# A change to a kernel

A Trainium2 kernel in raw Bass. Each change is traced through the code before it is run; then its result is given, and at the end why.

## The inputs

From the reference program:

~~~python
kernel_name = 'mk_hybrid_d1_jaxref_r8_0e676f'
~~~

The reference program's inputs, by name, type and shape:

~~~text
L0_attn_a_hidden_states: float32 [16, 256, 128]
L0_attn_a_in_proj_w: float32 [4864, 128]
L0_attn_a_in_proj_b: float32 [4864]
L0_attn_a_conv_w: float32 [2304, 4]
L0_attn_a_dt_bias: float32 [32]
L0_attn_a_A_log: float32 [32]
L0_attn_a_L: float32 [32, 15]
L0_attn_a_D: float32 [32]
L0_attn_a_norm_w: float32 [2048]
L0_attn_a_out_proj_w: float32 [128, 2048]
L0_attn_a_out_proj_b: float32 [128]
L0_attn_b_gate_W: float32 [1152, 128]
L0_attn_b_value_W: float32 [128, 128]
L0_attn_b_gamma: float32 [128]
L0_attn_b_beta: float32 [128]
L0_ffn_Wq: float32 [128, 128]
L0_ffn_bq: float32 [128]
L0_ffn_Wk: float32 [128, 128]
L0_ffn_bk: float32 [128]
L0_ffn_Wv: float32 [128, 128]
L0_ffn_bv: float32 [128]
L0_ffn_Wo: float32 [128, 128]
L0_ffn_bo: float32 [128]
L0_ffn_gW: float32 [128, 8]
L0_ffn_gb: float32 [8]
L0_ffn_W1: float32 [8, 128, 256]
L0_ffn_b1: float32 [8, 256]
L0_ffn_W2: float32 [8, 256, 128]
L0_ffn_b2: float32 [8, 128]
L0_ffn_ln1_g: float32 [128]
L0_ffn_ln1_b: float32 [128]
L0_ffn_ln2_g: float32 [128]
L0_ffn_ln2_b: float32 [128]
~~~

## The kernel

This version passes the check below. Parts that the changes do not touch are left out, as marked.

~~~python
import numpy as np
import concourse.bass as bass
from concourse import mybir
from concourse.alu_op_type import AluOpType as ALU
from contextlib import ExitStack
F32 = mybir.dt.float32
BF16 = mybir.dt.bfloat16
ACT = mybir.ActivationFunctionType
AX = mybir.AxisListType
P = 128
BATCH, T, HID = 16, 256, 128
NT = T // P
H, HD, NS, NLV_W, KCONV = 32, 64, 128, 15, 4
DIM = H * HD
NF = DIM // P
CONV = DIM + 2 * NS
NLV = T.bit_length() - 1
QT = 32
NQ = P // QT
NODES = QT - 1
LOW = QT.bit_length() - 1
HG = 8
NSML = H * (1 + NLV + 1)
OFF_MASK, OFF_NODE = 0, QT
NHI = 3
OFF_HIGH, OFF_TOP = 3 * H, 3 * H + 3 * NHI * NT
R_LOW, R_HIGH = QT + 3 * NODES, OFF_TOP + 3
NH, AD, FF, NE = 16, 8, 256, 8
SLOTROWS = 96
ROW_MAX = 9 * AD
SHIFTS = (-32, -16, -4, -1, 1, 4, 16, 32)
NG = len(SHIFTS) + 1
MAXSH = max(SHIFTS)
EPS = 1e-5
NEG = -1e30
UNITS = [(t, hg) for t in range(NT) for hg in range(H // HG)]
NU = len(UNITS)
N2 = NF // 2
PTS = 5
XS = 6
ATTS = 4
def bc(ap, axis, n):
    dims = [list(d) for d in ap.ap]
    dims.insert(axis, [0, n])
    return bass.AP(tensor=ap.tensor, offset=ap.offset, ap=dims)
def dram(ap, offset, dims):
    return bass.AP(tensor=ap.tensor, offset=ap.offset + offset, ap=dims)
def node_row(k, j):
    return sum(QT >> (i + 1) for i in range(k)) + j
def high_row(t, node):
    return OFF_HIGH + 3 * (NHI * t + node)
def shape_constants():
    c = {}
    c["ident"] = np.eye(P, dtype=np.float32)
    c["tri"] = np.triu(np.ones((P, P), np.float32))
    low = np.zeros((P, NQ, P), np.float32)
# ... lines 57 to 76 left out
    before = np.zeros((P, NE, NE), np.float32)
# ... lines 78 to 81 left out
PERIOD = """
# ... lines 83 to 111 left out
START = """
"""
SILU_SET = ("silu", "zact", "mix")
EXP_SET = {"gates": (2, 3, 4), "wexp": range(NU), "exps": range(NH // 4), "tail": (5,), "outp": (1,)}
def hop_words(text):
    for word in text.split():
        name, rest = word.split(".")
        step, n = rest.split("+")
        yield name[:-1], int(name[-1]), int(step), int(n)
def order():
    period = list(hop_words(PERIOD))
    runs = [(what, lay, n, step) for what, lay, step, n in hop_words(START) if n < BATCH]
# ... lines 124 to 128 left out
    for what, lay, n, step in runs:
# ... lines 130 to 135 left out
def banks_of(what, lay, n, k):
    if what == "gates":
        return 0, (0, 1, 2, 0, 1, 0, 0)[k]
    if what == "place":
        return 0, 1
    if what in ("conv", "zgate"):
        return 0, 2
    if what in ("qk", "xt"):
        return 0, 1
    if what == "weigh":
        return 0, 2 * (1 + UNITS[k][0])
    if what == "sum":
        return 0, 1
    if what == "ssq":
        return 0, int(k == 0)
    if what == "outp":
        return 0, int(k == 0)
    if what == "experts":
        return 1, int(k < 2)
    if what in ("up", "down"):
        return 1, 2 if what == "up" else 1
    if what == "mix":
        return 1, (0, 2)[k] if k < 2 else int(k <= NG + 2 - 1) if k < NG + 2 else int(k == NG + 2)
    return 1, {"fn": (0, 1), "q": (1, 1), "v": (1,), "smax": (4,) * 4, "maxt": (1,), "es": (4,) * 4,
               "ep": (1,) * 4, "tail": (2, 1, 1, 0, 1, 1, 0)}.get(what, (0,) * 9)[k]
def build(nc, d, out):
    hops = order()
    bank_at, nth, uses, seen_hops = {}, {}, [0] * 8, {}
    turn = [0, 0]
    for hop in hops:
        ring, n = banks_of(*hop)
        for j in range(n):
            b = 4 * ring + turn[ring] % 4
            bank_at[hop, j] = (b, uses[b])
            turn[ring] += 1
            uses[b] += 1
        key = (hop[0], hop[3])
# ... lines 173 to 175 left out
    with ctx:
        def sb(name, shape, dt=F32):
            return ctx.enter_context(nc.sbuf_tensor(name, shape, dt))
        def sem(name):
            return ctx.enter_context(nc.semaphore(name))
# ... lines 181 to 183 left out
        consts = gates_consts
        def load(name, shape, src, dt=F32):
            t = sb("c_" + name, shape, dt)
            consts.append((t[tuple(slice(None) for _ in shape)], src))
            return t
        def row_bc(ap, n):
            return dram(ap, 0, [[0, P], [1, n]])
# ... lines 191 to 194 left out
        ident = load("ident", [P, P], d["ident"])
        tri = load("tri", [P, P], d["tri"])
        head_ind = load("head_ind", [P, H], d["head_ind"])
        consts = conv_consts
        b_in = load("b_in", [P, 2 * NF + 2], d["in_b_cols"])
        conv_w = load("conv_w", [P, NF + 2, KCONV], d["conv_cols"])
        consts = in_consts
        w_in = load("w_in", [P, DIM + CONV], d["in_wT"])
        d_skip = load("d_skip", [P, H], row_bc(d["D"], H))
        consts = rest_consts
        w_out = load("w_out", [P, NF, HID], d["out_wT"])
        norm_w = load("norm_w", [P, NF], d["norm_cols"])
        b_out = load("b_out", [P, HID], row_bc(d["out_b"], HID))
        before = load("before", [P, NE * NE], d["before"])
        w_q, w_k, w_v, w_o = (load(n, [P, P], d[n]) for n in ("Wq", "Wk", "Wv", "Wo"))
        b_q, b_k = (load(n, [P, 1], d[n]) for n in ("bq", "bk"))
        b_v, b_o, ln1_g, ln1_b, ln2_g, ln2_b, mix_g, mix_b = (
            load(n, [P, HID], row_bc(d[n], HID))
            for n in ("bv", "bo", "ln1_g", "ln1_b", "ln2_g", "ln2_b", "gamma", "beta"))
        w_gate = load("w_gate", [P, NE], d["gW"])
        b_gate = load("b_gate", [P, NE], row_bc(d["gb"], NE))
        w_1 = load("w_1", [P, NE, FF], d["W1"])
        b_1 = load("b_1", [P, NE * FF // P], d["b1_cols"])
        w_2 = load("w_2", [P, NE * FF // P, HID], d["W2"])
        b_2 = load("b_2", [NE, HID], d["b2"])
        w_mix = load("w_mix", [P, NG * HID], d["gate_WT"])
        w_val = load("w_val", [P, HID], d["value_WT"])
        x_b = [sb(f"x_{i}", [P, NT, HID]) for i in range(XS)]
        xn_a = sb("xn_a", [P, NT, HID])
        xnT_a = sb("xnT_a", [P, T])
        SPL = sb("SPL", [P, NT, NSML])
        Z = sb("Z", [P, NF, T])
        at = 3 * NT * NSML + 3 * NT * H
        work = sb("work", [P, at + NT * 3 * NLV * H // 2])
        U, W1t, W2t = (work[:, k * NT * NSML:(k + 1) * NT * NSML].rearrange("p (i c) -> p i c", i=NT) for k in range(3))
        CL = W1t[:, :, 0:NLV * H].rearrange("p i (l h) -> p i l h", h=H)
        at = 3 * NT * NSML
        g_t, gr, ln_dt = (work[:, at + k * NT * H:at + (k + 1) * NT * H].rearrange("p (i h) -> p i h", i=NT)
                          for k in range(3))
        at += 3 * NT * H
        c_parts = work[:, at:at + NT * 3 * NLV * H // 2].bitcast(BF16).rearrange("p (i a c) -> p i a c", i=NT, a=3)
        xs_b = [work[:, (3 + 2 * k) * T:(5 + 2 * k) * T].rearrange("p (k t) -> p k t", k=2) for k in range(3)]
        bc_pair = work[:, 9 * T:11 * T].rearrange("p (k t) -> p k t", k=2)
# ... lines 238 to 245 left out
        X = sb("X", [P, NT, DIM])
# ... lines 247 to 259 left out
        eps_col = sb("eps_col", [P, 1])
        src_b = [sb(f"src{i}", [P, NT, HID]) for i in range(2)]
        srcT_b = [sb(f"srcT{i}", [P, T]) for i in range(2)]
        qkf = sb("qkf", [P, 2, T])
        qparts = sb("qparts", [P, 3, T], BF16)
        q_stack = sb("q_stack", [SLOTROWS, NH, T], BF16)
        k_stack = sb("k_stack", [SLOTROWS, NH, T], BF16)
        V9 = sb("V9", [P, NT, NH, 32])
        nmax = sb("nmax", [P, NT, NH])
        nmax_bf = sb("nmax_bf", [P, NT, NH], BF16)
        maxT = sb("maxT", [NH, T], BF16)
        pt_b = [sb(f"pt{i}", [P, 2, T]) for i in range(PTS)]
        O_sb = sb("O_sb", [P, 4, T])
        rden = sb("rden", [P, NT, NH])
        attnT = sb("attnT", [P, T])
        x1_b = [sb(f"x1_{i}", [P, NT, HID]) for i in range(2)]
        x1T_b = [sb(f"x1T_{i}", [P, T]) for i in range(2)]
        gate_l = sb("gate_l", [P, NT, NE])
        gate_e = sb("gate_e", [P, NT, NE])
        gate_s = sb("gate_s", [P, NT])
        w_e_b = [sb(f"w_e{i}", [P, NT, NE]) for i in range(2)]
        w_eT = sb("w_eT", [NE, T])
        hid_b = [[sb(f"hid{i}_{k}", [P, 2, T]) for k in range(2)] for i in range(2)]
        xs_first, bc_first = [hid_b[0][0], hid_b[0][1], hid_b[1][0]], hid_b[1][1]
        ff_b = [sb(f"ff{i}", [P, NT, HID]) for i in range(2)]
        gate_gq = [[f[:, :, :].rearrange("p i c -> p (i c)")[:, k * NT * NE * NE:(k + 1) * NT * NE * NE].rearrange(
            "p (i a b) -> p i a b", i=NT, a=NE) for k in range(2)] for f in ff_b]
        o_flat = O_sb[:, :, :].rearrange("p g t -> p (g t)")
        v_ext, mix_acc = o_flat[:, 0:T + 2 * MAXSH], o_flat[:, 2 * T:3 * T]
        st_a, mv_a, rs_a = sb("lnst_a", [P, NT, 6]), sb("lnmv_a", [P, NT, 2]), sb("lnrs_a", [P, NT])
        st_b = [sb(f"lnst{i}", [P, NT, 6]) for i in range(4)]
        mv_b = [sb(f"lnmv{i}", [P, NT, 2]) for i in range(4)]
        rs_b = [sb(f"lnrs{i}", [P, NT]) for i in range(4)]
        var_eps = sb("var_eps", [P, NT])
        neg_half = sb("neg_half", [P, NT])
        ps = [ctx.enter_context(nc.psum_tensor(f"ps{'AB'[i // 4]}{i % 4}", [P, 512], F32)) for i in range(8)]
        lvl_scr = nc.dram_tensor("lvl_scr", [3, NLV, T, H], BF16)[:, :, :, :]
        qk_scrd = [nc.dram_tensor(f"qk_scr{i}", [NH, ROW_MAX, T], BF16)[:, :, :] for i in range(2)]
        filled = [sem(f"filled{i}") for i in range(8)]
        drained = [sem(f"drained{i}") for i in range(8)]
# ... lines 300 to 324 left out
        def bank(hop, j=0):
            b, u = bank_at[hop, j]
            return ps[b], b, u
        def full(hop, j=0):
            b, u = bank_at[hop, j]
            return filled[b], u + 1
        def empty(hop, j=0):
            b, u = bank_at[hop, j]
            return drained[b], u + 1
        roots = {}
        for hop in hops:
# ... lines 336 to 338 left out
        for hop in hops:
# ... lines 340 to 342 left out
        for hop in hops:
# ... lines 344 to 348 left out
        def attn_hop(what, k, u):
            return attn_order[what, k][u]
        attn_order = {}
        for hop in hops:
            attn_order.setdefault((hop[0], hop[3]), []).append(hop)
        def tile_index(n, t, hg, s):
            return 17 * n + sum(1 + t_ for t_, _ in UNITS[:UNITS.index((t, hg))]) + s
        def att_free(a):
            n, i = divmod(a, 17)
            if i < 12:
                u = next(k for k in range(NU) if tile_index(0, *UNITS[k], UNITS[k][0]) >= i)
                return full(("sum", 0, n, u))
            if i < 15:
                return sq_done, 3 * n + (i - 12) + 1
            return full(("ssq", 0, n, 0)) if i == 15 else (ms_ready, n + 1)
        def pt_free(a):
            u, i = divmod(a, 16)
            g = i // 4
            return full(attn_hop("ep", g, u))
        class Own:
            def __init__(self, s):
                self.s, self.n = s, 0
            def step(self):
                self.n += 1
                return self.s, 1
            def now(self):
                return self.s, self.n
# ... lines 376 to 393 left out
        NLOADS = len(lvl_loads)
        def conv_tiles(k):
            return [NF, NF + 1] if k == 0 else [2 * k - 2, 2 * k - 1]
        def tap_count(n, c):
            return (NF + 2) * n + (c + 3 if c < NF else c - NF + 1)
        def silu_count(n, f2):
            return (N2 + 1) * n + (f2 + 2)
        def conv_pair(n, f2):
            if n == 0:
                return bc_first if f2 < 0 else xs_first[f2 % 3]
            return bc_pair if f2 < 0 else xs_b[f2 % 3]
# ... lines 405 to 463 left out
        def _(e):
            e.wait_ge(gates_loaded, 16 * len(gates_consts))
            for hop in hops:
                what, lay, n, k = hop
                if what == "gates" and k == 1:
# ... lines 469 to 472 left out
                    e.transpose(t[:, 0:P], xn_a[:, 0, :], ident[:, :])
                    e.transpose(t[:, P:T], xn_a[:, 1, :], ident[:, :]).then_inc(filled[b], 1)
                elif what == "gates" and k == 2:
                    e.wait_ge(*empty(("gates", 0, n, 1)))
# ... lines 477 to 592 left out
                elif what == "outp" and k < NT:
# ... lines 594 to 602 left out
                    if k == 1:
# ... lines 604 to 608 left out
                        e.matmul(ts[:, T + 1:T + 2], ssq[:, P:T], share[:, :], start=True, stop=True,
                                 skip_group_check=True).then_inc(ms_ready, 1)
                elif what == "fn" and k == 1:
                    t, b, u = bank(hop)
# ... lines 613 to 615 left out
                    e.transpose(t[:, 0:P], src_b[lay][:, 0, :], ident[:, :])
                    e.transpose(t[:, P:T], src_b[lay][:, 1, :], ident[:, :]).then_inc(filled[b], 1)
                elif what == "q":
                    t, b, u = bank(hop)
# ... lines 620 to 687 left out
                elif what == "tail" and k == 1:
# ... lines 689 to 692 left out
                    e.transpose(t[:, 0:P], ff_b[lay][:, 0, :], ident[:, :])
                    e.transpose(t[:, P:T], ff_b[lay][:, 1, :], ident[:, :]).then_inc(filled[b], 1)
                elif what == "tail" and k == 2:
                    t, b, u = bank(hop)
# ... lines 697 to 701 left out
                elif what == "tail" and k == 4:
                    t, b, u = bank(hop)
                    e.wait_ge(x1_ready, nth[hop] + 1)
                    if u:
                        e.wait_ge(drained[b], u)
                    e.transpose(t[:, 0:P], x1_b[lay][:, 0, :], ident[:, :])
                    e.transpose(t[:, P:T], x1_b[lay][:, 1, :], ident[:, :]).then_inc(filled[b], 1)
                elif what == "tail" and k == 5:
                    t, b, u = bank(hop)
                    e.wait_ge(*empty(("tail", lay, n, 4)))
                    if u:
                        e.wait_ge(drained[b], u)
                    e.matmul(t[:, 0:NE], x1T_b[lay][:, 0:P], w_gate[:, :], start=True, stop=True)
                    e.matmul(t[:, NE:2 * NE], x1T_b[lay][:, P:T], w_gate[:, :], start=True, stop=True).then_inc(filled[b], 1)
                elif what == "experts" and k == 0:
                    t, b, u = bank(hop)
                    e.wait_ge(we_ready, nth[hop] + 1)
                    if u:
                        e.wait_ge(drained[b], u)
                    e.transpose(t[0:NE, 0:P], w_e_b[lay][:, 0, :], ident[:, :])
                    e.transpose(t[0:NE, P:T], w_e_b[lay][:, 1, :], ident[:, :]).then_inc(filled[b], 1)
                elif what == "experts" and k == 1:
                    t, b, u = bank(hop)
                    e.wait_ge(*empty(("experts", lay, n, 0)))
                    if u:
                        e.wait_ge(drained[b], u)
                    e.matmul(t[:, 0:P], w_eT[:, 0:P], b_2[:, :], start=True, stop=True)
                    e.matmul(t[:, P:T], w_eT[:, P:T], b_2[:, :], start=True, stop=True).then_inc(filled[b], 1)
                elif what == "up":
                    for j in range(2):
                        t, b, u = bank(hop, j)
                        if u:
                            e.wait_ge(drained[b], u)
                        e.matmul(t[:, 0:T], w_1[:, k, j * P:(j + 1) * P], x1T_b[lay][:, :],
                                 start=True, stop=True).then_inc(filled[b], 1)
                elif what == "down":
                    t, b, u = bank(hop)
                    hb = hid_b[lay][k % 2]
                    e.wait_ge(*empty(("up", lay, n, k), 1))
                    if u:
                        e.wait_ge(drained[b], u)
                    for i in range(NT):
                        for j in range(2):
                            m = e.matmul(t[:, i * P:(i + 1) * P], hb[:, j, i * P:(i + 1) * P], w_2[:, 2 * k + j, :],
                                         start=(j == 0), stop=(j == 1))
                    m.then_inc(filled[b], 1)
                elif what == "mix" and k == 1:
# ... lines 749 to 752 left out
                    e.transpose(t[:, 0:P], src_b[1][:, 0, :], ident[:, :])
                    e.transpose(t[:, P:T], src_b[1][:, 1, :], ident[:, :]).then_inc(filled[b], 1)
                    t, b, u = bank(hop, 1)
                    e.wait_ge(*empty(hop, 0))
# ... lines 757 to 765 left out
                elif what == "mix" and k == NG + 2:
# ... lines 767 to 770 left out
                    e.transpose(t[:, 0:P], mix_acc[:, 0:P], ident[:, :])
                    e.transpose(t[:, P:T], mix_acc[:, P:T], ident[:, :]).then_inc(filled[b], 1)
        @block.scalar
        def _(e):
# ... lines 775 to 779 left out
            for hop in hops:
# ... lines 781 to 785 left out
                elif what == "gates" and k == 1:
                    t, b, u = bank(hop)
                    e.wait_ge(filled[b], u + 1)
                    e.activation(xnT_a[:, :], t[:, 0:T], ACT.Copy).then_inc(drained[b], 1)
                elif what == "gates" and k == 2:
                    e.wait_ge(*empty(hop, 0))
# ... lines 792 to 795 left out
                elif what == "gates" and k == 3:
                    e.wait_ge(w_ready, n + 1)
                    e.activation(SPL[:, :, :], W2t[:, :, :], ACT.Ln).then_inc(ln_ready, 1)
                    if n == 0:
                        e.wait_ge(setup_loaded, 32)
                        e.activation(low_sel[:, :, :].rearrange("p q s -> p (q s)"), zf[:, 0:NQ * P], ACT.Copy).then_inc(*own.step())
                        for i in range(3):
                            e.activation(high_sel[i][:, :], zf[:, (NQ + i) * P:(NQ + i + 1) * P], ACT.Copy).then_inc(*own.step())
                        e.activation(ident_bf[:, :], ident[:, :], ACT.Copy).then_inc(act_setup, 1)
                elif what == "gates" and k == 4:
                    e.wait_ge(cl_in, n + 1)
# ... lines 807 to 823 left out
                elif what == "qkc":
                    t, b, u = bank(("qk", 0, n, 0))
                    e.wait_ge(filled[b], u + 1)
                    e.activation(QK_all[:, :], t[:, 0:3 * P + NT], ACT.Copy).then_inc(drained[b], 1)
                elif what == "ocopy":
                    t, b, u = bank(("ep", lay, n, k))
                    e.wait_ge(filled[b], u + 1)
                    e.activation(O_sb[:, k, :], t[:, 0:T], ACT.Copy).then_inc(drained[b], 1)
                elif what == "silu":
                    e.wait_ge(conv_done, silu_count(n, k - 1))
# ... lines 834 to 842 left out
                elif what == "xcopy":
                    t, b, u = bank(("xt", 0, n, k))
                    e.wait_ge(filled[b], u + 1)
                    e.activation(X[:, :, k * 2 * P:(k + 1) * 2 * P], t[:, :].rearrange("p (i c) -> p i c", i=NT),
                                 ACT.Copy).then_inc(drained[b], 1)
                elif what == "wexp":
                    tt, hg = UNITS[k]
# ... lines 850 to 860 left out
                elif what == "ssq":
# ... lines 862 to 867 left out
                    if k == 3:
# ... lines 869 to 871 left out
                        ssq = att_b[(a + 1) % ATTS][:, 0:2, :].rearrange("p a t -> p (a t)")
                        e.activation(ssq, t[:, 0:T], ACT.Copy).then_inc(ssq_ready, 1)
                elif what == "outp" and k == 1:
                    t, b, u = bank(("ssq", 0, n, 0))
# ... lines 876 to 879 left out
                elif what == "fn" and k == 1:
                    t, b, u = bank(hop)
                    e.wait_ge(filled[b], u + 1)
                    e.activation(srcT_b[lay][:, :], t[:, 0:T], ACT.Copy).then_inc(drained[b], 1)
                elif what == "q":
                    t, b, u = bank(hop)
# ... lines 886 to 891 left out
                elif what == "maxt":
# ... lines 893 to 895 left out
                    e.wait_ge(filled[b], u + 1)
                    e.activation(maxT[:, :], t[:, :].bitcast(BF16)[0:NH, 0:T], ACT.Copy).then_inc(drained[b], 1)
                elif what == "exps":
                    for j in range(4):
# ... lines 900 to 902 left out
                            e.wait_ge(*pt_free(a - PTS))
                        e.wait_ge(filled[b], u + 1)
                        e.activation(pt_b[a % PTS][:, :, :].rearrange("p h q -> p (h q)"), t[:, :], ACT.Exp,
                                     scale=float(AD) ** -0.5).then_inc(drained[b], 1)
                elif what == "tail" and k == 1:
                    t, b, u = bank(hop)
                    e.wait_ge(filled[b], u + 1)
                    e.activation(attnT[:, :], t[:, 0:T], ACT.Copy).then_inc(drained[b], 1)
                elif what == "tail" and k == 4:
                    t, b, u = bank(hop)
                    e.wait_ge(filled[b], u + 1)
                    e.activation(x1T_b[lay][:, :], t[:, 0:T], ACT.Copy).then_inc(drained[b], 1)
                elif what == "tail" and k == 5:
                    e.wait_ge(gate_in, nth[hop] + 1)
                    e.activation(gate_e[:, :, :], gate_l[:, :, :], ACT.Exp).then_inc(gate_exp, 1)
                elif what == "experts" and k == 0:
                    t, b, u = bank(hop)
                    e.wait_ge(filled[b], u + 1)
                    e.activation(w_eT[:, :], t[0:NE, 0:T], ACT.Copy).then_inc(drained[b], 1)
                elif what == "relu":
                    if k >= 2:
                        e.wait_ge(*full(("down", lay, n, k - 2)))
                    for j in range(2):
                        t, b, u = bank(("up", lay, n, k), j)
                        e.wait_ge(filled[b], u + 1)
                        e.activation(hid_b[lay][k % 2][:, j, :], t[:, 0:T], ACT.Relu,
                                     bias=b_1[:, 2 * k + j:2 * k + j + 1]).then_inc(drained[b], 1)
                elif what == "mix" and k == 1:
                    t, b, u = bank(hop, 0)
                    e.wait_ge(filled[b], u + 1)
                    e.activation(srcT_b[1][:, :], t[:, 0:T], ACT.Copy).then_inc(drained[b], 1)
                    t, b, u = bank(hop, 1)
                    if n:
                        e.wait_ge(mix_prod, NG * n)
                    e.wait_ge(filled[b], u + 1)
                    e.activation(v_ext[:, MAXSH:MAXSH + T], t[:, 0:T], ACT.Copy, scale=0.5)
                    e.activation(v_ext[:, 0:MAXSH], t[:, T - MAXSH:T], ACT.Copy, scale=0.5)
                    e.activation(v_ext[:, MAXSH + T:], t[:, 0:MAXSH], ACT.Copy, scale=0.5).then_inc(drained[b], 1)
                elif what == "mix" and 2 <= k < NG + 2:
                    t, b, u = bank(hop)
# ... lines 943 to 947 left out
                elif what == "mix" and k == NG + 2:
# ... lines 949 to 951 left out
                    e.wait_ge(filled[b], u + 1)
                    e.activation(ff_b[0][:, :, :].rearrange("p i c -> p (i c)"), t[:, 0:T], ACT.Copy).then_inc(drained[b], 1)
        @block.vector
        def _(e):
            own = Own(dve_step)
            def stats_of(x, st, mv):
                for i in range(NT):
                    e.bn_stats(st[:, i, :], x[:, i, :]).then_inc(*own.step())
                e.wait_ge(*own.now())
                e.bn_aggr(mv[:, 0, :], st[:, 0, :]).then_inc(*own.step())
                return e.bn_aggr(mv[:, 1, :], st[:, 1, :])
            def normalise(y, x, mv, rs):
                for i in range(NT):
                    m = e.scalar_tensor_tensor(out=y[:, i, :], in0=x[:, i, :], scalar=mv[:, i, 0:1], in1=bc(rs[:, i], 1, HID),
                                               op0=ALU.subtract, op1=ALU.mult)
                    if i < NT - 1:
                        m.then_inc(*own.step())
                return m
            def ln_slot(what, lay):
                return (3 if lay else 2) if what == "experts" else 2 if what == "mix" else lay
# ... lines 972 to 975 left out
            e.wait_ge(gates_loaded, 16 * len(gates_consts))
            e.tensor_tensor(b_small[:, 0:H], b_small[:, 0:H], dt_bias[:, :], ALU.add).then_inc(*own.step())
            e.tensor_tensor(b_small[:, H:], b_small[:, H:], lvl_scale[:, :], ALU.mult).then_inc(*own.step())
            e.tensor_tensor(w_small[:, H:], w_small[:, H:], lvl_scale[:, :], ALU.mult).then_inc(*own.step())
# ... lines 980 to 982 left out
            for hop in hops:
# ... lines 984 to 991 left out
                elif what == "gates" and k == 2:
                    for i in range(NT):
# ... lines 994 to 998 left out
                        e.wait_ge(filled[b], u + 1)
                        e.tensor_tensor(U[:, i, :], t[:, 0:NSML], b_small[:, :], ALU.add).then_inc(drained[b], 1)
                    if n == 0:
                        e.wait_ge(conv_loaded, 16 * len(conv_consts))
# ... lines 1003 to 1014 left out
                elif what == "gates" and k == 3:
                    e.wait_ge(e_ready, n + 1)
                    e.scalar_tensor_tensor(out=W2t[:, :, :], in0=W1t[:, :, :], scalar=1.0, in1=W1t[:, :, :],
                                           op0=ALU.add, op1=ALU.max).then_inc(w_ready, 1)
                    e.wait_ge(w_ready, n + 1)
                    e.scalar_tensor_tensor(out=W1t[:, :, :], in0=W2t[:, :, :], scalar=-1.0, in1=W1t[:, :, :],
                                           op0=ALU.add, op1=ALU.subtract).then_inc(*own.step())
                    e.wait_ge(*own.now())
                    e.scalar_tensor_tensor(out=U[:, :, :], in0=U[:, :, :], scalar=0.0, in1=W1t[:, :, :],
                                           op0=ALU.max, op1=ALU.subtract).then_inc(*own.step())
                elif what == "gates" and k == 4:
                    e.wait_ge(ln_ready, n + 1)
                    e.wait_ge(*own.now())
                    e.tensor_tensor(SPL[:, :, :], SPL[:, :, :], U[:, :, :], ALU.add).then_inc(*own.step())
                    e.wait_ge(*own.now())
                    e.tensor_tensor(g_t[:, :, :], SPL[:, :, 0:H], bc(neg_a[:, :], 1, NT), ALU.mult).then_inc(g_ready, 1)
# ... lines 1031 to 1037 left out
                elif what == "gates" and k == 5:
                    e.wait_ge(*empty(("gates", 0, n, 4)))
                    e.wait_ge(cl_out, n + 1)
                    for i in range(NT):
                        e.tensor_tensor(CL[:, i, :, :], CL[:, i, :, :], bc(gc[:, i, :], 1, NLV), ALU.add).then_inc(cl_ready, 1)
                elif what == "gates" and k == 6:
                    e.wait_ge(cl_ready, NT * (n + 1))
# ... lines 1045 to 1063 left out
                elif what == "taps":
# ... lines 1065 to 1083 left out
                    e.wait_ge(*empty(("conv", 0, n, k), 1))
                    e.tensor_tensor(edge, edge, conv_edge[:, conv_tiles(k)[0]:conv_tiles(k)[0] + 2, :], ALU.add).then_inc(conv_done, 1)
                elif what == "coef":
                    if n == 0:
# ... lines 1088 to 1092 left out
                    e.wait_ge(*own.now())
                    e.tensor_tensor(ccoef[:, :, :], ccoef[:, :, :], bc(d_skip[:, :], 1, NT), ALU.add).then_inc(ccoef_ready, 1)
                elif what == "prod":
                    tt, hg = UNITS[k]
# ... lines 1097 to 1111 left out
                elif what == "ssq" and k == 0 and n == 0:
                    e.wait_ge(rest_loaded, 16 * len(rest_consts))
                    for f in range(NF):
                        m = e.tensor_scalar(w_out[:, f, :], w_out[:, f, :], norm_w[:, f:f + 1], None, ALU.mult)
                        m.then_inc(*(own.step() if f < NF - 1 else (dve_setup, 1)))
                elif what == "outp" and k == 2:
                    t, b, u = bank(("outp", 0, n, 0))
                    e.wait_ge(rms_ready, n + 1)
                    e.wait_ge(filled[b], u + 1)
                    e.scalar_tensor_tensor(out=osb[:, 0, :], in0=t[:, 0:P], scalar=rms[:, 0:1], in1=b_out[:, :],
                                           op0=ALU.mult, op1=ALU.add).then_inc(*own.step())
                    e.scalar_tensor_tensor(out=osb[:, 1, :], in0=t[:, P:T], scalar=rms[:, 1:2], in1=b_out[:, :],
                                           op0=ALU.mult, op1=ALU.add).then_inc(drained[b], 1)
                    e.wait_ge(*empty(("outp", 0, n, 0)))
                    e.tensor_tensor(xb[:, :, :], xb[:, :, :], osb[:, :, :], ALU.add).then_inc(*own.step())
                elif what == "fn" and k == 0:
                    if lay:
# ... lines 1129 to 1171 left out
                elif what == "tail" and k == 2:
                    t, b, u = bank(hop)
                    e.wait_ge(src_bo, bo_adds[lay, n])
                    e.wait_ge(filled[b], u + 1)
                    e.tensor_tensor(x1_b[lay][:, :, :], t[:, 0:T].rearrange("p (i c) -> p i c", c=HID), src_b[lay][:, :, :],
                                    ALU.add).then_inc(drained[b], 1)
                elif what == "tail" and k == 3:
                    x1 = x1_b[lay]
                    e.wait_ge(*empty(("tail", lay, n, 2)))
                    stats_of(x1, st_b[lay], mv_b[lay]).then_inc(var_ready, 1)
                elif what == "tail" and k == 4:
                    x1 = x1_b[lay]
                    e.wait_ge(rstd_ready, roots["tail", lay, n, 3])
                    normalise(x1, x1, mv_b[lay], rs_b[lay]).then_inc(x1_normal, 1)
                elif what == "tail" and k == 5:
                    t, b, u = bank(hop)
                    e.wait_ge(filled[b], u + 1)
                    e.tensor_tensor(gate_l[:, :, :], t[:, 0:NT * NE].rearrange("p (i n) -> p i n", n=NE),
                                    bc(b_gate[:, :], 1, NT), ALU.add).then_inc(drained[b], 1)
                    e.wait_ge(*empty(hop))
                    e.tensor_reduce(gate_s[:, :], gate_l[:, :, :], AX.X, ALU.max).then_inc(*own.step())
                    e.wait_ge(*own.now())
                    e.tensor_tensor(gate_l[:, :, :], gate_l[:, :, :], bc(gate_s[:, :], 2, NE), ALU.subtract).then_inc(gate_in, 1)
                elif what == "tail" and k == 6:
                    gate_g, gate_q = gate_gq[lay]
                    w_e = w_e_b[lay]
                    mine, other = bc(gate_l[:, :, :], 3, NE), bc(gate_l[:, :, :], 2, NE)
                    e.wait_ge(gate_in, nth[hop] + 1)
                    e.tensor_tensor(gate_q[:, :, :, :], other, mine, ALU.is_equal).then_inc(sel_cmp, 1)
                    e.tensor_tensor(gate_g[:, :, :, :], other, mine, ALU.is_gt).then_inc(sel_cmp, 1)
                    e.wait_ge(gate_exp, nth[hop] + 1)
                    e.tensor_reduce(gate_s[:, :], gate_e[:, :, :], AX.X, ALU.add).then_inc(*own.step())
                    e.wait_ge(*own.now())
                    e.reciprocal(gate_s[:, :], gate_s[:, :]).then_inc(*own.step())
                    e.wait_ge(*own.now())
                    e.tensor_tensor(gate_e[:, :, :], gate_e[:, :, :], bc(gate_s[:, :], 2, NE), ALU.mult).then_inc(*own.step())
                    e.wait_ge(sel_ready, nth[hop] + 1)
                    e.tensor_reduce(w_e[:, :, :], gate_g[:, :, :, :], AX.X, ALU.add).then_inc(*own.step())
                    e.wait_ge(*own.now())
                    e.scalar_tensor_tensor(out=w_e[:, :, :], in0=w_e[:, :, :], scalar=1.5, in1=gate_e[:, :, :],
                                           op0=ALU.is_lt, op1=ALU.mult).then_inc(we_ready, 1)
                elif what == "experts" and k == 1:
                    t, b, u = bank(hop)
                    e.wait_ge(filled[b], u + 1)
                    e.tensor_tensor(ff_b[lay][:, :, :], t[:, 0:T].rearrange("p (i c) -> p i c", c=HID), x1_b[lay][:, :, :],
                                    ALU.add).then_inc(drained[b], 1)
                elif what == "acc":
                    ff, w_e = ff_b[lay], w_e_b[lay]
                    t, b, u = bank(("down", lay, n, k))
                    e.wait_ge(*(empty(("experts", lay, n, 1)) if k == 0 else empty(("down", lay, n, k - 1))))
                    e.wait_ge(filled[b], u + 1)
                    for i in range(NT):
                        m = e.scalar_tensor_tensor(out=ff[:, i, :], in0=t[:, i * P:(i + 1) * P], scalar=w_e[:, i, k:k + 1],
                                                   in1=ff[:, i, :], op0=ALU.mult, op1=ALU.add)
                    m.then_inc(drained[b], 1)
                elif what == "experts" and k == 2:
                    e.wait_ge(*empty(("down", lay, n, NE - 1)))
                    stats_of(ff_b[lay], st_b[ln_slot(what, lay)], mv_b[ln_slot(what, lay)]).then_inc(var_ready, 1)
                elif what == "experts" and k == 3:
                    ff, s = ff_b[lay], ln_slot(what, lay)
                    e.wait_ge(rstd_ready, roots["experts", lay, n, 2])
                    normalise(ff, ff, mv_b[s], rs_b[s]).then_inc(ff_normal, 1)
                elif what == "mix" and k == 0:
                    e.wait_ge(ff_taken, ends["experts", 0, n, 3])
                    stats_of(xb, st_b[2], mv_b[2]).then_inc(var_ready, 1)
                elif what == "mix" and k == 1:
                    e.wait_ge(rstd_ready, roots["mix", lay, n, 0])
                    normalise(src_b[1], xb, mv_b[2], rs_b[2]).then_inc(mixn_ready, 1)
                elif what == "mix" and 2 <= k < NG + 2:
                    j = k - 2
                    shift = ((0,) + SHIFTS)[j]
                    th, prod = hid_b[0][j % 2][:, 0, :], (mix_acc[:, :] if j == 0 else hid_b[0][j % 2][:, 1, :])
                    if j == 0:
                        e.wait_ge(*empty(("mix", lay, n, 1), 1))
# ... lines 1246 to 1248 left out
                    e.scalar_tensor_tensor(out=prod, in0=th, scalar=1.0, in1=v_ext[:, MAXSH + shift:MAXSH + shift + T],
                                           op0=ALU.add, op1=ALU.mult).then_inc(mix_prod, 1)
                elif what == "mix" and k == NG + 2:
                    e.wait_ge(*empty(hop))
                    stats_of(ff_b[0], st_b[2], mv_b[2]).then_inc(var_ready, 1)
                elif what == "mix" and k == NG + 3:
                    ff = ff_b[0]
# ... lines 1256 to 1258 left out
        def _(e):
            own = Own(pool_step)
            def affine(y, g, b):
                e.tensor_tensor(y[:, :, :], y[:, :, :], bc(g[:, :], 1, NT), ALU.mult).then_inc(*own.step())
                e.wait_ge(*own.now())
                return e.tensor_tensor(y[:, :, :], y[:, :, :], bc(b[:, :], 1, NT), ALU.add)
            e.memset(neg_half[:, :], -0.5).then_inc(*own.step())
            e.wait_ge(*own.now())
            for hop in hops:
                what, lay, n, k = hop
                xb = x_b[n % XS]
                if hop in roots:
                    slot = 2 if what == "mix" else (3 if lay else 2) if what == "experts" else lay
                    mv, rs = (mv_a, rs_a) if what == "gates" else (mv_b[slot], rs_b[slot])
                    e.wait_ge(var_ready, roots[hop])
                    e.tensor_scalar(var_eps[:, :], mv[:, :, 1], EPS, None, ALU.add).then_inc(*own.step())
                    e.wait_ge(*own.now())
                    e.tensor_tensor(rs[:, :], var_eps[:, :], neg_half[:, :], ALU.pow).then_inc(rstd_ready, 1)
# ... lines 1277 to 1282 left out
                elif what == "gates" and k == 5 and n == 0:
                    e.wait_ge(dve_setup, 1)
                    for q in range(NQ):
                        e.tensor_copy(low_buf[0:QT, q * QT:(q + 1) * QT, :], bc(ident[0:QT, 0:QT], 2, H)).then_inc(*own.step())
                elif what == "bcp":
                    e.wait_ge(silu_done, silu_count(n, -1))
                    e.tensor_tensor(bc_prod[:, :], conv_pair(n, -1)[:, 0, :], conv_pair(n, -1)[:, 1, :], ALU.mult).then_inc(bc_product, 1)
                elif what == "gates" and k == 6:
# ... lines 1291 to 1302 left out
                    if n == 0:
                        for q in range(NQ, T // QT):
                            e.tensor_copy(low_buf[0:QT, q * QT:(q + 1) * QT, :], bc(ident[0:QT, 0:QT], 2, H)).then_inc(
                                *(own.step() if q < T // QT - 1 else (pool_setup, 1)))
                        e.memset(q_stack[:, :, :], 0.0).then_inc(*own.step())
# ... lines 1308 to 1314 left out
                elif what == "q":
# ... lines 1316 to 1329 left out
                    if k == 1:
                        e.wait_ge(rest_loaded, 16 * len(rest_consts))
                        e.wait_ge(*full(("fn", lay, n, 1)))
                        e.tensor_tensor(src_b[lay][:, :, :], src_b[lay][:, :, :], bc(b_o[:, :], 1, NT), ALU.add).then_inc(src_bo, 1)
                elif what == "tail" and k == 4:
                    e.wait_ge(x1_normal, nth[hop] + 1)
                    affine(x1_b[lay], ln1_g, ln1_b).then_inc(x1_ready, 1)
                elif what == "tail" and k == 6:
                    gate_g, gate_q = gate_gq[lay]
                    e.wait_ge(sel_cmp, 2 * (nth[hop] + 1))
                    e.tensor_tensor(gate_q[:, :, :, :], gate_q[:, :, :, :],
                                    bc(before[:, :].rearrange("p (a b) -> p a b", b=NE), 1, NT), ALU.mult).then_inc(*own.step())
                    e.wait_ge(*own.now())
                    e.tensor_tensor(gate_g[:, :, :, :], gate_g[:, :, :, :], gate_q[:, :, :, :], ALU.add).then_inc(sel_ready, 1)
                elif what == "experts" and k == 3:
                    ff = ff_b[lay]
                    e.wait_ge(ff_normal, ends[hop])
                    affine(ff, ln2_g, ln2_b).then_inc(*own.step())
                    e.wait_ge(*own.now())
                    e.tensor_tensor(xb[:, :, :], xb[:, :, :], ff[:, :, :], ALU.add).then_inc(ff_taken, 1)
                elif what == "mix" and 3 <= k < NG + 2:
                    j = k - 2
                    e.wait_ge(mix_prod, NG * n + j + 1)
                    if j > 1:
                        e.wait_ge(mix_sum, (NG - 1) * n + j - 1)
                    e.tensor_tensor(mix_acc[:, :], mix_acc[:, :], hid_b[0][j % 2][:, 1, :], ALU.add).then_inc(mix_sum, 1)
                elif what == "mix" and k == NG + 3:
                    ff = ff_b[0]
                    e.wait_ge(ff_normal, ends[hop])
                    affine(ff, mix_g, mix_b).then_inc(*own.step())
                    e.wait_ge(*own.now())
                    e.tensor_tensor(xb[:, :, :], xb[:, :, :], ff[:, :, :], ALU.add).then_inc(ff_taken, 1)
                elif what == "own":
                    tt, hg = UNITS[k]
# ... lines 1364 to 1368 left out
                    if n or k >= 2:
                        e.wait_ge(*full(("sum", 0, n, k - 2) if k >= 2 else ("sum", 0, n - 1, NU - 2 + k)))
                    e.tensor_tensor(own_b[k % 2][:, :].rearrange("p (h c) -> p h c", c=HD),
                                    X[:, tt, h0 * HD:(h0 + HG) * HD].rearrange("p (h c) -> p h c", c=HD),
                                    bc(ccoef[:, tt, h0:h0 + HG], 2, HD), ALU.mult).then_inc(own_done, 1)
def lay_out(i):
    def f(a):
        return np.ascontiguousarray(a)
    a = {k: np.asarray(v) for k, v in i.items()}
    pa, pb, pf = "L0_attn_a_", "L0_attn_b_", "L0_ffn_"
    w, b = a[pa + "in_proj_w"], a[pa + "in_proj_b"]
    n_big = DIM + CONV
    lvl_w = w[n_big + H:].reshape(H, NLV_W, HID).transpose(1, 0, 2)[:NLV + 1].reshape(-1, HID)
    lvl_b = b[n_big + H:].reshape(H, NLV_W).T[:NLV + 1].reshape(-1)
    o = {
        "x": a[pa + "hidden_states"],
        "in_wT": f(w[:n_big].T), "in_b_cols": f(b[:n_big].reshape(-1, P).T),
        "small_wT": f(np.concatenate([w[n_big:n_big + H], lvl_w]).T),
        "small_b": np.concatenate([b[n_big:n_big + H], lvl_b]),
        "dt_bias": a[pa + "dt_bias"], "A_log": a[pa + "A_log"], "D": a[pa + "D"],
        "L_lvl": f(a[pa + "L"].T[:NLV + 1]).reshape(-1),
        "conv_cols": f(a[pa + "conv_w"].reshape(-1, P, KCONV).transpose(1, 0, 2)),
        "norm_cols": f(a[pa + "norm_w"].reshape(-1, P).T),
        "out_wT": f(a[pa + "out_proj_w"].T.reshape(NF, P, HID).transpose(1, 0, 2)), "out_b": a[pa + "out_proj_b"],
        "gate_WT": f(a[pb + "gate_W"].T), "value_WT": f(a[pb + "value_W"].T),
        "gamma": a[pb + "gamma"], "beta": a[pb + "beta"],
        "bq": a[pf + "bq"].reshape(P, 1), "bk": a[pf + "bk"].reshape(P, 1),
        "W1": f(a[pf + "W1"].transpose(1, 0, 2)),
        "b1_cols": f(a[pf + "b1"].reshape(-1, P).T),
        "W2": f(a[pf + "W2"].reshape(-1, P, HID).transpose(1, 0, 2)), "b2": a[pf + "b2"],
    }
    for n in ("Wq", "Wk", "Wv", "Wo", "bv", "bo", "gW", "gb", "ln1_g", "ln1_b", "ln2_g", "ln2_b"):
        o[n] = a[pf + n]
    o.update(shape_constants())
    return o
def kernel(**inputs):
    import concourse.bacc as _bacc
    from concourse.bass_utils import run_bass_kernel_spmd as _run
    nc = _bacc.Bacc("TRN2", target_bir_lowering=False, num_devices=1, dynamic_dma_scratch_size=1024)
    arrays = lay_out(inputs)
    d = {n: nc.dram_tensor("in_" + n, v.shape, mybir.dt.from_np(v.dtype), kind="ExternalInput").ap()
         for n, v in arrays.items()}
    out = nc.dram_tensor("out_0", (BATCH, T, HID), F32, kind="ExternalOutput").ap()
    build(nc, d, out)
    r = _run(nc, [{"in_" + n: v for n, v in arrays.items()}], core_ids=[0])
    return r.results[0]["out_0"]
~~~

## The check

Each version is built for the chip and then run in the instruction-level simulator with its race detector on. The run must end, and the outputs must be finite and agree with the reference within bounds. A version can fail by a data race, a semaphore race, a deadlock, NaN or inf, wrong values, a read of memory that it has not written, or a refusal by the build. The simulator fills memory that was never written with NaN and refuses most reads of bytes that still belong to an earlier tile. The race detector takes semaphore waits and drains, with what follows from them, as order. Queue order serves between TensorE's matmuls and transposes, except in the row-tile case below; on another engine it does not order a compute instruction's write after an earlier compute instruction's read, whatever the distance. It also counts as data races, when nothing orders them, two engines on one PSUM bank and 32-partition quadrant, reads included; two matmuls from different row tiles of one tiling mode into one bank and quadrant; and two Pool instructions in which different Q7 cores both read or both write the same 16 partitions, the cores being counted from each operand's start partition. A wait on an engine's compute instruction covers its earlier compute instructions. Most reads of SBUF or PSUM bytes last written under another tensor's name are refused, padding included.

## Change 1, to the kernel above

~~~diff
--- before.py
+++ after.py
@@ -27,6 +27,8 @@
 R_LOW, R_HIGH = QT + 3 * NODES, OFF_TOP + 3
 NH, AD, FF, NE = 16, 8, 256, 8
 SLOTROWS = 96
+WE_STEP = 32
+WE_ROWS = WE_STEP + NE
 ROW_MAX = 9 * AD
 SHIFTS = (-32, -16, -4, -1, 1, 4, 16, 32)
 NG = len(SHIFTS) + 1
@@ -151,7 +153,7 @@
     if what == "outp":
         return 0, int(k == 0)
     if what == "experts":
-        return 1, int(k < 2)
+        return 1, (1, 2, 0, 0)[k]
     if what in ("up", "down"):
         return 1, 2 if what == "up" else 1
     if what == "mix":
@@ -216,7 +218,7 @@
         w_1 = load("w_1", [P, NE, FF], d["W1"])
         b_1 = load("b_1", [P, NE * FF // P], d["b1_cols"])
         w_2 = load("w_2", [P, NE * FF // P, HID], d["W2"])
-        b_2 = load("b_2", [NE, HID], d["b2"])
+        b_2 = load("b_2", [WE_ROWS, HID], d["b2"])
         w_mix = load("w_mix", [P, NG * HID], d["gate_WT"])
         w_val = load("w_val", [P, HID], d["value_WT"])
         x_b = [sb(f"x_{i}", [P, NT, HID]) for i in range(XS)]
@@ -277,8 +279,8 @@
         gate_l = sb("gate_l", [P, NT, NE])
         gate_e = sb("gate_e", [P, NT, NE])
         gate_s = sb("gate_s", [P, NT])
-        w_e_b = [sb(f"w_e{i}", [P, NT, NE]) for i in range(2)]
-        w_eT = sb("w_eT", [NE, T])
+        w_e_b = [sb(f"w_e{i}", [P, NT, WE_STEP]) for i in range(2)]
+        w_eT = sb("w_eT", [WE_ROWS, P])
         hid_b = [[sb(f"hid{i}_{k}", [P, 2, T]) for k in range(2)] for i in range(2)]
         xs_first, bc_first = [hid_b[0][0], hid_b[0][1], hid_b[1][0]], hid_b[1][1]
         ff_b = [sb(f"ff{i}", [P, NT, HID]) for i in range(2)]
@@ -718,15 +720,18 @@
                     e.wait_ge(we_ready, nth[hop] + 1)
                     if u:
                         e.wait_ge(drained[b], u)
-                    e.transpose(t[0:NE, 0:P], w_e_b[lay][:, 0, :], ident[:, :])
-                    e.transpose(t[0:NE, P:T], w_e_b[lay][:, 1, :], ident[:, :]).then_inc(filled[b], 1)
+                    e.transpose(t[0:WE_ROWS, 0:P], w_e_b[lay][:, :, :].rearrange("p i c -> p (i c)")[:, 0:WE_ROWS],
+                                ident[:, :]).then_inc(filled[b], 1)
                 elif what == "experts" and k == 1:
-                    t, b, u = bank(hop)
                     e.wait_ge(*empty(("experts", lay, n, 0)))
-                    if u:
-                        e.wait_ge(drained[b], u)
-                    e.matmul(t[:, 0:P], w_eT[:, 0:P], b_2[:, :], start=True, stop=True)
-                    e.matmul(t[:, P:T], w_eT[:, P:T], b_2[:, :], start=True, stop=True).then_inc(filled[b], 1)
+                    for i in range(NT):
+                        t, b, u = bank(hop, i)
+                        if u:
+                            e.wait_ge(drained[b], u)
+                    for i in range(NT):
+                        t, b, u = bank(hop, i)
+                        r = i * WE_STEP
+                        e.matmul(t[:, 0:P], w_eT[r:r + NE, :], b_2[r:r + NE, :], start=True, stop=True).then_inc(filled[b], 1)
                 elif what == "up":
                     for j in range(2):
                         t, b, u = bank(hop, j)
@@ -918,7 +923,7 @@
                 elif what == "experts" and k == 0:
                     t, b, u = bank(hop)
                     e.wait_ge(filled[b], u + 1)
-                    e.activation(w_eT[:, :], t[0:NE, 0:T], ACT.Copy).then_inc(drained[b], 1)
+                    e.activation(w_eT[:, :], t[0:WE_ROWS, 0:P], ACT.Copy).then_inc(drained[b], 1)
                 elif what == "relu":
                     if k >= 2:
                         e.wait_ge(*full(("down", lay, n, k - 2)))
@@ -1194,7 +1199,9 @@
                     e.tensor_tensor(gate_l[:, :, :], gate_l[:, :, :], bc(gate_s[:, :], 2, NE), ALU.subtract).then_inc(gate_in, 1)
                 elif what == "tail" and k == 6:
                     gate_g, gate_q = gate_gq[lay]
-                    w_e = w_e_b[lay]
+                    w_e = w_e_b[lay][:, :, 0:NE]
+                    if n == 0:
+                        e.memset(w_e_b[lay][:, :, NE:WE_STEP], 0.0).then_inc(*own.step())
                     mine, other = bc(gate_l[:, :, :], 3, NE), bc(gate_l[:, :, :], 2, NE)
                     e.wait_ge(gate_in, nth[hop] + 1)
                     e.tensor_tensor(gate_q[:, :, :, :], other, mine, ALU.is_equal).then_inc(sel_cmp, 1)
@@ -1211,14 +1218,14 @@
                     e.scalar_tensor_tensor(out=w_e[:, :, :], in0=w_e[:, :, :], scalar=1.5, in1=gate_e[:, :, :],
                                            op0=ALU.is_lt, op1=ALU.mult).then_inc(we_ready, 1)
                 elif what == "experts" and k == 1:
-                    t, b, u = bank(hop)
-                    e.wait_ge(filled[b], u + 1)
-                    e.tensor_tensor(ff_b[lay][:, :, :], t[:, 0:T].rearrange("p (i c) -> p i c", c=HID), x1_b[lay][:, :, :],
-                                    ALU.add).then_inc(drained[b], 1)
+                    for i in range(NT):
+                        t, b, u = bank(hop, i)
+                        e.wait_ge(filled[b], u + 1)
+                        e.tensor_tensor(ff_b[lay][:, i, :], t[:, 0:P], x1_b[lay][:, i, :], ALU.add).then_inc(drained[b], 1)
                 elif what == "acc":
                     ff, w_e = ff_b[lay], w_e_b[lay]
                     t, b, u = bank(("down", lay, n, k))
-                    e.wait_ge(*(empty(("experts", lay, n, 1)) if k == 0 else empty(("down", lay, n, k - 1))))
+                    e.wait_ge(*(empty(("experts", lay, n, 1), 1) if k == 0 else empty(("down", lay, n, k - 1))))
                     e.wait_ge(filled[b], u + 1)
                     for i in range(NT):
                         m = e.scalar_tensor_tensor(out=ff[:, i, :], in0=t[:, i * P:(i + 1) * P], scalar=w_e[:, i, k:k + 1],
@@ -1395,7 +1402,8 @@
         "bq": a[pf + "bq"].reshape(P, 1), "bk": a[pf + "bk"].reshape(P, 1),
         "W1": f(a[pf + "W1"].transpose(1, 0, 2)),
         "b1_cols": f(a[pf + "b1"].reshape(-1, P).T),
-        "W2": f(a[pf + "W2"].reshape(-1, P, HID).transpose(1, 0, 2)), "b2": a[pf + "b2"],
+        "W2": f(a[pf + "W2"].reshape(-1, P, HID).transpose(1, 0, 2)),
+        "b2": np.concatenate([a[pf + "b2"], np.zeros((WE_STEP - NE, HID), np.float32), a[pf + "b2"]]),
     }
     for n in ("Wq", "Wk", "Wv", "Wo", "bv", "bo", "gW", "gb", "ln1_g", "ln1_b", "ln2_g", "ln2_b"):
         o[n] = a[pf + n]
~~~

### Trace

1. Hunks, in the diff's order.
   - Constants `WE_STEP = 32` and `WE_ROWS = 40`.
   - `banks_of` for "experts": (1, 1, 0, 0) becomes (1, 2, 0, 0) on ring 1.
   - `b_2`: [8, 128] becomes [40, 128].
   - `w_e_b`: [P, 2, 8] becomes [P, 2, 32]. `w_eT`: [8, 256] becomes [40, 128].
   - TensorE experts 0: one transpose into t[0:40, 0:128]. Experts 1: two banks, both drain waits first, then two matmuls with operands at partitions 0 and 32.
   - ScalarE experts 0: copy of 40 rows by 128 columns.
   - VectorE tail 6: `w_e` is a slice, with a pad memset at n == 0. Experts 1: a loop over two banks. "acc": `empty(..., 1)`.
   - `lay_out`: b2 is padded and repeated.

2. Layout of the transposed data. `w_e_b[lay][:, :, :].rearrange("p i c -> p (i c)")` has 64 columns, and column i*32+c is token block i, expert c. The slice 0:40 holds experts of block 0 in columns 0..7, pad in 8..31, and experts of block 1 in 32..39. After the transpose, row r holds column r, so rows 0..7 are block 0 and rows 32..39 are block 1, each over the block's 128 tokens. For i=0, r=0 and the matmul takes w_eT[0:8]. For i=1, r=32 and it takes w_eT[32:40]. The right operand is b_2[0:8] or b_2[32:40]. The host array stacks 8 rows of b2, 24 zero rows and 8 rows of b2, which is 40 rows and equals the load shape. Each product is [128 tokens, 128 features], as before. The values agree.

3. Pad bytes: who writes columns 8..31 of block 0 before the first transpose? `e.memset(w_e_b[lay][:, :, NE:WE_STEP], 0.0)` runs in tail 6 at n == 0 for each `lay`, so each of the two buffers is zeroed once. Later rounds write only `w_e_b[lay][:, :, 0:NE]`, so the zeros stay. The transpose does `e.wait_ge(we_ready, nth[hop] + 1)`, and that increment is on a later VectorE instruction in the same hop. A wait covers the engine's earlier ones, so the memset is ordered too. The pad columns 40..63 are written and never read. No NaN enters the identity product.

4. Does the added `own.step()` disturb VectorE's counts? `Own` counts in Python, so the next `e.wait_ge(*own.now())`, after the `gate_e` reduce, includes the memset. It sits before the first write of `w_e` as well, so even a coarse overlap of the two strided regions is ordered. The printed lines of other engines wait on named semaphores, not on `dve_step`.

5. Operand legality. The transpose has stationary [128, 40] and moving ident [128, 128], and writes 40 partitions from 0 in 128 fp32 columns, within one bank. The ScalarE copy reads t[0:40, 0:128] from partition 0 into w_eT of the same shape. The second matmul starts both operands at partition 32 with K=8. The Trainium skill's page on TensorE requires a row position of 0, 32, 64 or 96 matching where both operands start in SBUF, and 32 meets that. The output starts at PSUM partition 0 with M=128. `b_2[r:r + NE, :]` at 32..39 lies inside 40 rows.

6. Row tiles. The two matmuls are 32-row tiles 0 and 32, which may overlap in time. Can they meet in one bank and quadrant? `banks_of` gives the hop two entries, and `b = 4 * ring + turn[ring] % 4` moves on by one for each, so j=0 and j=1 are adjacent and distinct mod 4, for example banks 6 and 7, or 7 and 4. The Trainium skill's PSUM page restricts different row tiles only on one bank. A later user of either bank waits `drained[b], u`, and VectorE drains each bank after its own `filled`. That rules out a cross-tile write into a shared bank.

7. Semaphore counts. Each (hop, j) owns one use: experts 0 fills once and ScalarE drains once. Experts 1 fills once per bank with `.then_inc(filled[b], 1)` inside the loop, and VectorE drains once per bank, also inside the loop. With u=0 the wait is filled ≥ 1; with u=5 it is filled ≥ 6 and the fill waits drained ≥ 5. No use is left without a fill or a drain. While VectorE reads bank j=0, TensorE may still write bank j=1, which is a different bank.

8. The first "acc". It waits `empty(("experts", lay, n, 1), 1)`, the drain by the i=1 add. The i=0 add is earlier on VectorE, so both halves of `ff` are covered before ff[:, 0, :] is read. Had the index stayed 0, only the first half would be covered; it was moved.

9. Reuse of buffers. Is the next write of w_eT ordered after both matmul reads? ScalarE waits `filled` of the next experts 0 transpose. That transpose waits `we_ready`, which VectorE raises after the experts 1 adds when the hops keep that order, and those adds waited on both fills; in any case the transpose follows the matmuls on TensorE, whose matmuls complete in program order by the Trainium skill's TensorE page. The next write of w_e follows "acc" reads through `empty(("down", lay, n, NE - 1))` in experts 2. The gate scratch in `ff_b` is read by a reduce that increments `own`, followed by `own.now()`, before the adds overwrite it.

10. Deadlock through the extra bank. Experts 1 now waits on both drains before either matmul. The j=1 wait looks four ring-1 allocations back: past j=0 and experts 0. With no other hop between, that reaches tail 4, whose drain is the ScalarE copy to x1T. That copy precedes tail 5, so it closes in the plain sequence. With the other layer interleaved, the risk is "es": `pt_free(a - PTS)` makes exps of group g, j=1 wait for "ep" of g-1 (a=4g+1, a-5=4g-4). If experts 1 sat between es g and ep g-1, its j=1 would wait for that drain. One allocation in that gap would already have put ep g-1 itself on the j=1 bank, which is a cycle the earlier version would have met as well. So that placement cannot occur in a schedule that ended.

11. If ep g-1 comes first after es g, experts 1 takes the banks of es j=1 and j=2, and their exps need nothing later. For up 0 and up 1 after experts 1, the wait falls on VectorE adds in the same hop as the fill, or on relu drains. The hop lists in PERIOD and most of `order` are left out, so the remaining interleavings cannot be run by hand. Nothing printed forms a cycle.

12. Space. `w_e_b` grows by 2*2*24*4 = 384 bytes per partition, `w_eT` shrinks from 1024 to 512, and `b_2` stays at 512. The total falls.

13. Weighing. The data layout, counts, pad, row positions and reuse orders all hold on the printed lines. The riskiest new access is the transpose reading pad columns 8..31, closed by the memset at n == 0 under `we_ready`. The residue is a bank wait in the unseen hop order. The forecast is a pass.

Verdict before the run: it passes the check (chance of passing: 84 in 100).

### Result

The version passed the check. It also gave the right result on a Trainium2 chip.

## Why change 1 passed

A near version failed with a data race:

~~~text
PsumBankConflict: PSUM bank conflict (core 0): PE WRITE(psB0) and the earlier PE WRITE(psB0) both use PSUM bank 4, partitions 0-31, and nothing orders them: the earlier instruction is PE instruction #768 and engine PE is only synchronized with PE instructions through #767. PSUM collision: two Tensor Engine matmuls from different row tiles (stationary operands at SBUF partitions 0 and 32, tiling mode 32x128) write the same PSUM bank quadrant (partitions 0-127 and 0-127) without ordering. The PE array runs different row tiles of one tiling mode concurrently; on trn2 this is NRT error 1004 (PSUM_COLLISION) at 4 or more fp32 columns per matmul and silently wrong sums at 1-2 columns.
[cut]
~~~

From that version to this one:

~~~diff
--- before.py
+++ after.py
@@ -154,5 +154,5 @@
         return 0, int(k == 0)
     if what == "experts":
-        return 1, int(k < 2)
+        return 1, (1, 2, 0, 0)[k]
     if what in ("up", "down"):
         return 1, 2 if what == "up" else 1
@@ -724,13 +724,13 @@
                                 ident[:, :]).then_inc(filled[b], 1)
                 elif what == "experts" and k == 1:
-                    t, b, u = bank(hop)
                     e.wait_ge(*empty(("experts", lay, n, 0)))
-                    if u:
-                        e.wait_ge(drained[b], u)
                     for i in range(NT):
+                        t, b, u = bank(hop, i)
+                        if u:
+                            e.wait_ge(drained[b], u)
+                    for i in range(NT):
+                        t, b, u = bank(hop, i)
                         r = i * WE_STEP
-                        m = e.matmul(t[:, i * P:(i + 1) * P], w_eT[r:r + NE, :], b_2[r:r + NE, :], start=True, stop=True,
-                                     skip_group_check=True)
-                    m.then_inc(filled[b], 1)
+                        e.matmul(t[:, 0:P], w_eT[r:r + NE, :], b_2[r:r + NE, :], start=True, stop=True).then_inc(filled[b], 1)
                 elif what == "up":
                     for j in range(2):
@@ -1219,12 +1219,12 @@
                                            op0=ALU.is_lt, op1=ALU.mult).then_inc(we_ready, 1)
                 elif what == "experts" and k == 1:
-                    t, b, u = bank(hop)
-                    e.wait_ge(filled[b], u + 1)
-                    e.tensor_tensor(ff_b[lay][:, :, :], t[:, 0:T].rearrange("p (i c) -> p i c", c=HID), x1_b[lay][:, :, :],
-                                    ALU.add).then_inc(drained[b], 1)
+                    for i in range(NT):
+                        t, b, u = bank(hop, i)
+                        e.wait_ge(filled[b], u + 1)
+                        e.tensor_tensor(ff_b[lay][:, i, :], t[:, 0:P], x1_b[lay][:, i, :], ALU.add).then_inc(drained[b], 1)
                 elif what == "acc":
                     ff, w_e = ff_b[lay], w_e_b[lay]
                     t, b, u = bank(("down", lay, n, k))
-                    e.wait_ge(*(empty(("experts", lay, n, 1)) if k == 0 else empty(("down", lay, n, k - 1))))
+                    e.wait_ge(*(empty(("experts", lay, n, 1), 1) if k == 0 else empty(("down", lay, n, k - 1))))
                     e.wait_ge(filled[b], u + 1)
                     for i in range(NT):
~~~

The easiest place to break is the pair of matmuls in "experts" k == 1. With `r = i * WE_STEP`, their stationary operands `w_eT[r:r + NE, :]` start at partitions 0 and 32, so they are different row tiles, and both write all 128 output partitions. The deciding rule, stated by the message and by the Trainium skill's PSUM page, is that two row tiles of one tiling mode must not write one PSUM bank and quadrant without ordering. TensorE queue order does not supply it.

The near version gave the hop one bank and wrote `t[:, i * P:(i + 1) * P]` for both i: disjoint columns, same bank. Its run reports exactly that on `psB0`, bank 4, with "stationary operands at SBUF partitions 0 and 32".

Here `(1, 2, 0, 0)[k]` gives the hop two entries, `turn[ring] += 1` puts them on adjacent ring banks, and `bank(hop, i)` sends each matmul to its own. Moving both `drained` waits ahead of both matmuls also puts no wait between them. Each bank has one fill and one drain, and "acc" waits on `empty(("experts", lay, n, 1), 1)`, the second drain.

The kernel before the change used `w_eT[:, 0:P]` and `w_eT[:, P:T]`, both from partition 0, so sharing a bank was safe there. The changed version, with its two banks, also gave the right result on a Trainium2 chip.

The trace in hindsight. The forecast was right. Step 6 decided it: it asked whether row tiles 0 and 32 can meet in one bank and closed it with the bank counter, the point on which the near version failed.

One sentence of step 11 is incomplete: with experts 0, experts 1 and up 0 in plain sequence, the j=1 bank of up 0 is that of experts 0, whose drain is the ScalarE copy to `w_eT`, neither a VectorE add nor a relu drain. It does no harm, because experts 1 has already waited on that drain. Recounted: `w_e_b` grows 2·2·24·4 = 384 bytes, `w_eT` falls from 1024 to 512, and block 1 lands on rows 32 to 39.

Steps 10 and 11 lean on the hop order, which is left out; step 10's argument about es and ep placements is conditional, and it also rests on TensorE lines for those hops that are left out. Step 9's hedge "when the hops keep that order" leans on it too. The pass settles the deadlock doubt for this order only; other orders are not run.

To carry over. When a matmul's operands move to another 32-partition start, check whether a neighbouring matmul from a different row tile writes the same PSUM bank and quadrant. Within one tiling mode, disjoint columns and TensorE queue order do not separate them; separate banks do.
